# A change to a kernel

A Trainium2 kernel in raw Bass. Each change is traced through the code before it is run; then its result is given, and at the end why.

## The inputs

From the reference program:

~~~python
kernel_name = 'mk_cond_resid_d2_seqx_r8_54c99b'
~~~

The reference program's inputs, by name, type and shape:

~~~text
x: float32 [64, 32, 512]
itok_B_8_3872: int32 [64]
itok_B_2_6: int32 [64]
L0_cond_log_dt: float32 [32]
L0_cond_C: float32 [32, 64, 2]
L0_cond_log_A_real: float32 [32, 64]
L0_cond_A_imag: float32 [32, 64]
L0_cond_D: float32 [32]
L1_cond_W_gate: float32 [1376, 512]
L1_cond_W_up: float32 [1376, 512]
L1_cond_W_down: float32 [512, 1376]
L1_cond_A_gate: float32 [1, 16, 16, 512]
L1_cond_B_gate: float32 [1, 16, 1376, 16]
L1_cond_A_up: float32 [1, 16, 16, 512]
L1_cond_B_up: float32 [1, 16, 1376, 16]
L1_cond_A_down: float32 [1, 16, 16, 1376]
L1_cond_B_down: float32 [1, 16, 512, 16]
~~~

## The kernel

This version passes the check below. Parts that the changes do not touch are left out, as marked.

~~~python
from contextlib import ExitStack
import concourse.bass as bass
from concourse import mybir
F32 = mybir.dt.float32
F32R = mybir.dt.float32r
I32 = mybir.dt.int32
ALU = mybir.AluOpType
ACT = mybir.ActivationFunctionType
P = 128
NB, NH, NL = 64, 32, 512
KB = NL // P
NM = 64
NF = 1376
FB = -(-NF // P)
Q = 32
FLAST = NF - (FB - 1) * P
R = 16
BT = 4
NT = NB // BT
LR = BT * R
CH = [(0, 512), (512, 512), (1024, NF - 1024)]
NC = len(CH)
BLK = [(0, 4), (4, 4), (8, 3)]
WG = 2 * NF
AW = KB * 2 * R
DW = FB * R
DA_W = 288
DB_W = NL - DA_W
RC = 4
PAIRS = NH // 2
PA, PB = 32, 16
HG = 8
NG = NH // HG
LOG2E, LN2_HI = 1.4426950408889634, 0.693359375
LN2_LO = 0.6931471805599453 - LN2_HI
PI = 3.141592653589793
PI_HI = 3.140625
PI_LO = PI - PI_HI
MAGIC = 12582912.0
ABS_BITS = 0x7FFFFFFF
# ... lines 41 to 44 left out
def program(nc, xT, xr, wgu, wd, atab, dtab, btab, bdtab, prm, lens, idx, out):
    top = ExitStack()
    with top:
        def sem(name):
            return top.enter_context(nc.semaphore(name))
        def sb(scope, name, shape, dt=F32):
            return scope.enter_context(nc.sbuf_tensor(name, shape, dt))
        xrow = nc.dram_tensor("xrow", (2 * P, NL), F32, kind="Internal")
        hrow = nc.dram_tensor("hrow", (FB * P, P), F32, kind="Internal")
        kpad = nc.dram_tensor("kpad", (NH, P + NL), F32, kind="Internal")
        w_hi = sb(top, "w_hi", [P, KB, WG], F32R)
        with ExitStack() as landing:
            w_raw = sb(landing, "w_raw", [P, KB, WG])
        w_lo = sb(top, "w_lo", [P, KB, WG], F32R)
        x = sb(top, "x", [P, NH, KB, NB])
        ident = sb(top, "ident", [P, P])
        amask = sb(top, "amask", [P, BT])
# ... lines 62 to 67 stand in the diff
            ab = sb(pk, "ab", [P, 2, HG, PA + PB])
            e1 = sb(pk, "e1", [P, 2, HG, PA + PB])
            e2 = sb(pk, "e2", [P, 2, HG, PA])
            gg = sb(pk, "gg", [P, NG, HG, PA + PB])
            small = sb(pk, "small", [P, 37, NH])
            lvec = sb(pk, "lvec", [P, PA + PB])
# ... lines 74 to 80 left out
        a_gu = sb(top, "a_gu", [P, KB * 2, BT, R])
        a_raw = sb(top, "a_raw", [P, BT, AW])
        ad_raw = sb(top, "ad_raw", [P, BT, DW])
# ... lines 84 to 93 left out
        x_hi = sb(top, "x_hi", [P, KB, P], F32R)
        x_lo = sb(top, "x_lo", [P, KB, P], F32R)
        with ExitStack() as pa:
            with ExitStack() as pz:
                zeros = sb(pz, "zeros", [NH, P])
            toep = sb(pa, "toep", [P, RC, 2, NL])
            um = sb(pa, "um", [P, RC, 2 * KB * NB])
            lmask = sb(pa, "lmask", [P, KB, NB], I32)
            k_sb = sb(pa, "k_sb", [PA, NG, HG, PB])
        bd_spl = sb(top, "bd_spl", [P, NL], F32R)
        h_act = sb(top, "h_act", [P, 512])
        spare = sb(top, "spare", [P, 1])
        y_sb = sb(top, "y_sb", [P, NL])
        h_sq = sb(top, "h_sq", [P, 512])
        x_sq = sb(top, "x_sq", [P, NL])
        h_raw = [sb(top, f"h_raw{i}", [P, 4, P]) for i in range(2)]
        t_m = sb(top, "t_m", [P, NH, BT])
        t_hi = sb(top, "t_hi", [P, P], F32R)
        t_lo = sb(top, "t_lo", [P, P], F32R)
# ... lines 113 to 119 left out
        ps_da = top.enter_context(nc.psum_tensor("ps_da", [P, 512], F32))
        ps_db = top.enter_context(nc.psum_tensor("ps_db", [P, 512], F32))
        ps_x = [top.enter_context(nc.psum_tensor(f"ps_x{i}", [P, 512], F32)) for i in range(2)]
# ... lines 123 to 127 left out
        prm_in, len_in, idx_in = sem("prm_in"), sem("len_in"), sem("idx_in")
        x_in = [sem(f"x_in{g}") for g in range(NG)]
        consts, ident_s, amask_ok, amaskw_ok, amask_ps, amaskt_ok = (
            sem("consts"), sem("ident_s"), sem("amask_ok"), sem("amaskw_ok"), sem("amask_ps"), sem("amaskt_ok"))
# ... lines 132 to 142 stand in the diff
        a_in = sem("a_in")
        ag_ok = sem("ag_ok")
        b_in, d_in = sem("b_in"), sem("d_in")
        bd_in = sem("bd_in")
        b_hi, b_lo = sem("b_hi"), sem("b_lo")
        bd_hi, bd_lo = sem("bd_hi"), sem("bd_lo")
        ad_hi, ad_lo = sem("ad_hi"), sem("ad_lo")
        xt_ok, xhi_ok, xlo_ok = sem("xt_ok"), sem("xhi_ok"), sem("xlo_ok")
        a_ps, tm_ok, thi_ok, tlo_ok = sem("a_ps"), sem("tm_ok"), sem("thi_ok"), sem("tlo_ok")
        g_ps, u_ps, silu_ok, act_ok = sem("g_ps"), sem("u_ps"), sem("silu_ok"), sem("act_ok")
# ... lines 153 to 158 stand in the diff
                                                   sem("tdlo_ok"))
        y_ps, y_ok, y_out = sem("y_ps"), sem("y_ok"), sem("y_out")
        def wait(eng, s, v):
            if not isinstance(v, int) or v > 0:
# ... lines 163 to 172 left out
        for c in range(NC):
            for kb in range(KB):
# ... lines 175 to 183 left out
        w_in = [sem(f"w_in{n}") for n in range(len(pieces))]
        w_top, w_rem_pool, w_rem_dve = sem("w_top"), sem("w_rem_pool"), sem("w_rem_dve")
        DT, NAR, DAR, DAI = 8, 9, 10, 11
        def taps_rows(g):
            return bass.AP(tensor=kpad, offset=g * HG * (P + NL) + P, ap=[[PB, PA], [P + NL, HG], [1, PB]])
        def shifted_taps(pair):
            return bass.AP(tensor=kpad, offset=pair * (2 * (P + NL)) + 1, ap=[[1, P], [P + NL, 2], [1, NL]])
        block = top.enter_context(nc.Block())
        @block.sync
        def _(sp):
# ... lines 194 to 199 left out
                             xT[:, h0 * w:(h0 + nh) * w]).then_inc(x_in[g], 16)
            def store_taps(g):
                sp.wait_ge(k_ready, g + 1)
                sp.dma_start(taps_rows(g), k_sb[:, g, :, :]).then_inc(k_out[g], 16)
# ... lines 204 to 210 stand in the diff
                sp.dma_start(um[:, slot, :], xr[bass.ds(pair * P, P), :]).then_inc(um_in[slot], 16)
            def indices(a, q):
                return [sp.value_load(idx_sb[0:1, bass.ds((2 * a + q) * BT + b, 1)], min_val=0, max_val=15)
                        for b in range(BT)]
            def load_a(t, ids):
                wait(sp, ag_ok, t)
                for b in range(BT):
                    src = atab[bass.ds(ids[b], 1), :, :].rearrange("a p n -> (a p) n")
                    sp.dma_start(a_raw[:, b, :], src).then_inc(a_in, 16)
            def load_ad(t, ids):
                wait(sp, ad_lo, t)
                for b in range(BT):
                    src = dtab[bass.ds(ids[b], 1), :, :].rearrange("a p n -> (a p) n")
                    sp.dma_start(ad_raw[:, b, :], src).then_inc(d_in, 16)
# ... lines 225 to 229 left out
            for pair in range(RC):
                load_um(pair, pair, True)
            load_x(0, 0)
            load_x(0, 1)
            for n in range(2 * KB):
                load_piece(n)
# ... lines 236 to 242 stand in the diff
                    load_x(1, pair)
            load_x(2, 0)
            store_taps(1)
            load_x(2, 1)
            for pair in range(RC, 2 * RC):
                load_um(pair, pair - RC, False)
                load_toep(pair, pair - RC, 1)
                if pair >= RC + 2:
                    store_taps(pair - RC)
                    load_x(3, pair - RC - 2)
            def load_b(t, ids):
                wait(sp, u_ps, NC * t)
                for up in range(2):
                    for b in range(BT):
                        src = btab[bass.ds(ids[b], 1), up * R:(up + 1) * R, :].rearrange("a r n -> (a r) n")
                        sp.dma_start(b_raw[up * LR + b * R:up * LR + (b + 1) * R, :], src).then_inc(b_in, 16)
            def load_bd(t, ids):
                wait(sp, bd_lo, t)
                for b in range(BT):
                    src = bdtab[bass.ds(ids[b], 1), :, :].rearrange("a r n -> (a r) n")
                    sp.dma_start(bd_raw[b * R:(b + 1) * R, :], src).then_inc(bd_in, 16)
            def store_x(t, slot):
                sp.wait_ge(xsq_ok, t + 1)
                for part in range(P // Q):
                    src = x_sq[part * Q:(part + 1) * Q, :].rearrange("q (k j p) -> q k j p", p=Q, k=KB)
                    into = bass.AP(tensor=xrow, offset=slot * P * NL + part * Q,
                                   ap=[[NL, Q], [P, KB], [Q * NL, P // Q], [1, Q]])
                    sp.dma_start(into, src).then_inc(xrow_out, 16)
            def load_y(t, slot, into):
                wait(sp, y_out, 16 * t)
                sp.dma_start(into, xrow.ap()[slot * P:(slot + 1) * P, :]).then_inc(y_in, 16)
# ... lines 274 to 289 left out
            def store_h(t, c):
                col, w = CH[c]
                sp.wait_ge(hsq_ok, NC * t + c + 1)
                for part in range(P // Q):
                    rows = x_sq if c == 1 else h_sq
                    src = rows[part * Q:(part + 1) * Q, 0:w].rearrange("q (f t) -> q f t", t=Q)
                    into = bass.AP(tensor=hrow, offset=col * P + part * Q, ap=[[P, Q], [Q * P, w // Q], [1, Q]])
                    sp.dma_start(into, src).then_inc(h_out[c], 16)
            def load_h(t, c):
# ... lines 299 to 301 left out
                src = bass.AP(tensor=hrow, offset=f0 * P * P, ap=[[P, P], [P * P, full], [1, P]])
                sp.dma_start(h_raw[c % 2][:, 0:full, :], src).then_inc(h_in[c], 16)
# ... lines 304 to 307 left out
            def body(a, q, k, last):
# ... lines 309 to 325 left out
                if last:
                    sp.wait_ge(htlo_ok, (NC + 1) * t)
# ... lines 328 to 341 left out
        def _(pool):
            nc.gpsimd.memset(zeros[:, :], 0.0).then_inc(consts, 1)
            nc.gpsimd.iota(lvec[:, 0:PA], pattern=[[PB, PA]], base=0, channel_multiplier=0,
                           allow_small_or_imprecise_dtypes=True).then_inc(consts, 1)
            nc.gpsimd.iota(lvec[:, PA:PA + PB], pattern=[[1, PB]], base=0, channel_multiplier=0,
                           allow_small_or_imprecise_dtypes=True).then_inc(consts, 1)
# ... lines 348 to 353 stand in the diff
                                    pattern=[[-1, P]], channel_multiplier=1).then_inc(ident_s, 1)
            nc.gpsimd.memset(amask[:, :], SCALE).then_inc(amask_ok, 1)
            pool.wait_ge(amask_ok, 1)
            for h in range(2):
                v = amask[h * LR:(h + 1) * LR, :]
                nc.gpsimd.affine_select(out=v, in_=v, compare_op=ALU.is_ge, fill=0.0, base=0,
                                        pattern=[[-R, BT]], channel_multiplier=1).then_inc(amask_ok, 1)
            pool.wait_ge(amask_ok, 3)
            for h in range(2):
                v = amask[h * LR:(h + 1) * LR, :]
                nc.gpsimd.affine_select(out=v, in_=v, compare_op=ALU.is_ge, fill=0.0, base=R - 1,
                                        pattern=[[R, BT]], channel_multiplier=-1).then_inc(amask_ok, 1)
            def rem_part(n):
                pool.wait_ge(w_top, n + 1)
                nc.gpsimd.tensor_tensor(pieces[n][3], pieces[n][1], pieces[n][2].bitcast(F32),
# ... lines 369 to 375 stand in the diff
            pool.wait_ge(a_in, 16 * BT)
            pack_a(0)
            def body(a, q, k, last):
                if not last:
                    t = 2 * a + q + 1
# ... lines 381 to 391 stand in the diff
        def _(act):
            def top_part(n):
                act.wait_ge(w_in[n], 16)
                nc.scalar.copy(pieces[n][2], pieces[n][1]).then_inc(w_top, 1)
            def magnitudes(g):
                for h in range(g * HG, (g + 1) * HG):
                    ins = nc.scalar.activation(gg[:, g, h - g * HG, :], lvec[:, :], ACT.Exp, scale=small[:, DAR, h:h + 1])
                ins.then_inc(mag_done, 1)
            def trig(g):
# ... lines 401 to 404 left out
                nc.scalar.activation(e1[0:NM, s, :, :], ab[0:NM, s, :, :], ACT.Sin, bias=half_pi[0:NM, :],
                                     scale=-1.0).then_inc(trig_done, 1)
                nc.scalar.activation(e1[NM:P, s, :, :], rr[NM:P, s, :, :], ACT.Sin).then_inc(trig_done, 1)
                nc.scalar.activation(e2[0:NM, s, :, :], rr[0:NM, s, :, 0:PA], ACT.Sin).then_inc(trig_done, 1)
                nc.scalar.activation(e2[NM:P, s, :, :], ab[NM:P, s, :, 0:PA], ACT.Sin, bias=half_pi[NM:P, :],
                                     scale=-1.0).then_inc(trig_done, 1)
            act.wait_ge(amask_ok, 5)
            nc.scalar.copy(amask_w[:, :, :], amask[0:LR, :].unsqueeze(1).broadcast_to([LR, NH, BT])).then_inc(amaskw_ok, 1)
            act.wait_ge(consts, 5)
            act.wait_ge(dar_ok, 1)
            magnitudes(0)
            act.wait_ge(ang_in, 1)
            nc.scalar.activation(small[:, 16, :], small[:, 14, :], ACT.Sin).then_inc(ang_out, 1)
# ... lines 418 to 425 stand in the diff
            trig(2)
            for n in range(2, 4):
                top_part(n)
            trig(3)
            for n in range(4, 2 * KB):
# ... lines 431 to 437 stand in the diff
                wait(act, u_ps, NC * t)
                nc.scalar.copy(b_top[:, :], b_raw[:, :]).then_inc(b_hi, 1)
            def ht_hi_part(t, c):
                f0, nf = BLK[c]
                raw, full = h_raw[c % 2], nf if c < NC - 1 else nf - 1
                act.wait_ge(h_in[c], 16 * (1 + nf - full) * (t + 1))
                wait(act, down_ps, NC * (t - 1) + c + 1)
# ... lines 445 to 447 left out
            def turned_hi_part(c):
                f0, nf = BLK[c]
                ps, full = ps_turn[c], nf if c < NC - 1 else nf - 1
                act.wait_ge(ht_ps, c + 1)
                nc.scalar.copy(ht_hi[:, f0:f0 + full, :],
                               ps[:, 0:full * P].rearrange("p (f t) -> p f t", t=P)).then_inc(hthi_ok, 1)
                if full < nf:
                    nc.scalar.copy(ht_hi[0:FLAST, f0 + full, :], ps[0:FLAST, full * P:nf * P]).then_inc(hthi_ok, 1)
            def ad_hi_part(t):
                act.wait_ge(d_in, 16 * BT * (t + 1))
                wait(act, down_ps, NC * t)
                nc.scalar.copy(wd_hi[:, :, NL:NL + LR].rearrange("p f (b r) -> p f b r", r=R),
                               ad_raw[:, :, :].rearrange("p b (f r) -> p f b r", r=R)).then_inc(ad_hi, 1)
            def bd_hi_part(t):
                act.wait_ge(bd_in, 16 * BT * (t + 1))
                wait(act, y_ps, t)
                nc.scalar.copy(bd_spl[0:LR, :], bd_raw[:, :]).then_inc(bd_hi, 1)
            def body(a, q, k, last):
                t = 2 * a + q
                def silu(c):
                    n = NC * t + c
                    act.wait_ge(g_ps, n + 1)
# ... lines 470 to 515 left out
            nc.scalar.copy(x_hi[:, :, 0:(NH - 4) * BT], xt[:, :, 0:(NH - 4) * BT]).then_inc(x0_hi, 1)
            act.wait_ge(xt_ok, 2)
            nc.scalar.copy(x_hi[:, :, (NH - 4) * BT:P], xt[:, :, (NH - 4) * BT:P]).then_inc(xhi_ok, 1)
            act.wait_ge(k_ready, NG)
# ... lines 520 to 525 left out
            td_hi_part(NT - 1)
        @block.vector
        def _(dve):
            count = [0]
# ... lines 530 to 539 stand in the diff
                return small[:, i:i + n, :]
            V = nc.vector
            def exp_parts(src, at, n, beside=None):
                def step(ins, i):
                    chain(ins, True, beside, i)
                q_, s_, r_, k_ = sm(at, n), sm(at + n, n), sm(at + 2 * n, n), sm(at + 3 * n, n)
                step(V.tensor_scalar(r_, src, 88.0, -87.0, ALU.min, ALU.max), 0)
                step(V.tensor_scalar(s_, r_, LOG2E, MAGIC + 127.0, ALU.mult, ALU.add), 1)
                step(V.tensor_scalar(k_, s_, MAGIC + 127.0, None, ALU.subtract), 2)
                step(V.tensor_scalar(s_.bitcast(I32), s_.bitcast(I32), 23, None, ALU.logical_shift_left), 3)
                step(V.scalar_tensor_tensor(out=r_, in0=k_, scalar=-LN2_HI, in1=r_, op0=ALU.mult, op1=ALU.add), 4)
                step(V.scalar_tensor_tensor(out=r_, in0=k_, scalar=-LN2_LO, in1=r_, op0=ALU.mult, op1=ALU.add), 5)
                step(V.tensor_scalar(q_, r_, 1 / 5040, None, ALU.mult), 6)
# ... lines 553 to 558 stand in the diff
            step(V.memset(sgn[NM:P, :], -1.0), False)
            prm_ = lambda i, n=1: prm_sb[:, i:i + n, :]
            dve.wait_ge(prm_in, 16)
            AI2, C1AI, C0AI, N2, WR, WI, U = 22, 23, 24, 25, 26, 27, 28
            def mode_step(i):
                C0, C1, AI = prm_(3), prm_(4), prm_(2)
                ops = (lambda: V.tensor_tensor(sm(AI2), AI, AI, ALU.mult),
# ... lines 566 to 580 stand in the diff
                       lambda: V.tensor_tensor(sm(WI), sm(WI), sm(N2), ALU.mult),
                       lambda: V.tensor_scalar(sm(U), sm(WR), sgn[:, :], 2.0, ALU.mult, ALU.mult),
                       lambda: V.tensor_scalar(sm(U + 1), sm(WI), sgn[:, :], -2.0, ALU.mult, ALU.mult),
# ... lines 584 to 590 stand in the diff
                                   op1=ALU.mult).then_inc(dar_ok, 1)
            step(V.tensor_tensor(sm(DAI), prm_(2), sm(DT), ALU.mult))
            dve.wait_ge(consts, 5)
            def phase_step(g, i):
                s = g % 2
                hs = slice(g * HG, (g + 1) * HG)
                shape = [P, HG, PA + PB]
                t_, r_, a_ = th[:, s], rr[:, s], ab[:, s]
                if i > 0:
                    dve.wait_ge(phase_done, 5 * g + i)
                if i == 0:
                    ins = V.tensor_tensor(r_, small[:, DAI, hs].unsqueeze(2).broadcast_to(shape),
                                          lvec[:, :].unsqueeze(1).broadcast_to(shape), ALU.mult)
                elif i == 1:
                    ins = V.tensor_scalar(t_, r_, 1 / PI, MAGIC, ALU.mult, ALU.add)
                elif i == 2:
                    ins = V.tensor_scalar(a_, t_, MAGIC, None, ALU.subtract)
                elif i == 3:
                    ins = V.scalar_tensor_tensor(out=r_, in0=a_, scalar=-PI_HI, in1=r_, op0=ALU.mult, op1=ALU.add)
                elif i == 4:
                    ins = V.scalar_tensor_tensor(out=r_, in0=a_, scalar=-PI_LO, in1=r_, op0=ALU.mult, op1=ALU.add)
                else:
                    ins = V.tensor_scalar(a_.bitcast(I32), r_.bitcast(I32), ABS_BITS, None, ALU.bitwise_and)
                ins.then_inc(phase_done if i < 5 else trig_in, 1)
            def phases(g, first=0):
                for i in range(first, 6):
                    phase_step(g, i)
            def length_mask_step(i):
                if i == 0:
                    dve.wait_ge(len_in, 16)
                    V.tensor_copy(len_f[:, :], len_i[:, :]).then_inc(mask_done, 1)
                elif i <= KB:
                    if i == 1:
# ... lines 624 to 652 stand in the diff
            products = sm(PROD, 4).rearrange("p (g c) h -> p g c h", g=2)
            step(V.tensor_tensor(sm(25, 2), products[:, :, 0, :], products[:, :, 1, :], ALU.add))
            def taps(g):
                dve.wait_ge(k_ps, g + 1)
                step(V.tensor_copy(k_sb[:, g, :, :], ps_k[g % 2][0:PA, 0:HG * PB].rearrange("a (h b) -> a h b", b=PB)))
                V.scalar_tensor_tensor(out=k_sb[0:1, g, :, 0], in0=k_sb[0:1, g, :, 0], scalar=1.0,
                                       in1=prm_sb[0:1, 5, g * HG:(g + 1) * HG], op0=ALU.add,
                                       op1=ALU.add).then_inc(k_ready, 1)
            def tables(g):
                s = g % 2
                hs = slice(g * HG, (g + 1) * HG)
# ... lines 664 to 669 stand in the diff
                dve.wait_ge(trig_done, 4 * g + 4)
                w_ = ab[:, s, :, 0:PA]
                step(V.tensor_tensor(w_, c1[:, :, 0:PA], pr, ALU.mult), False)
                step(V.tensor_tensor(c2, c2, pi_, ALU.mult))
                step(V.tensor_tensor(c2, c2, w_, ALU.add))
                V.tensor_tensor(c2, c2, g_[:, :, 0:PA], ALU.mult).then_inc(tab_ready, 1)
                V.tensor_tensor(c1[:, :, PA:], c1[:, :, PA:], g_[:, :, PA:], ALU.mult).then_inc(tab_ready, 1)
            def add_conv(pair):
                dve.wait_ge(conv_ps, pair + 1)
                dve.wait_ge(x_in[2 * pair // HG], 32)
                V.copy_predicated(x[:, 2 * pair:2 * pair + 2, :, :].rearrange("p h k b -> p h (k b)"),
                                  lmask[:, :, :].rearrange("p k b -> p (k b)").unsqueeze(1).broadcast_to([P, 2, KB * NB]),
                                  ps_c[pair % RC][:, :].rearrange("p (h n) -> p h n", h=2)).then_inc(x1_ok, 1)
# ... lines 683 to 689 left out
            def rem_part(n):
                dve.wait_ge(w_top, n + 1)
                V.tensor_tensor(pieces[n][3], pieces[n][1], pieces[n][2].bitcast(F32),
                                ALU.subtract).then_inc(w_rem_dve, 1)
# ... lines 694 to 717 left out
            def x_lo_part(t):
                dve.wait_ge(xhi_ok, t + 1)
                V.tensor_tensor(x_lo[:, :, :], xt[:, :, :], x_hi[:, :, :].bitcast(F32),
                                ALU.subtract).then_inc(xlo_ok, 1)
# ... lines 722 to 725 left out
            def b_lo_part(t):
                dve.wait_ge(b_hi, t + 1)
                V.tensor_tensor(b_rem[:, :], b_raw[:, :], b_top[:, :].bitcast(F32), ALU.subtract).then_inc(b_lo, 1)
            def ad_lo_part(t):
                dve.wait_ge(ad_hi, t + 1)
                cols = lambda w: w[:, :, NL:NL + LR].rearrange("p f (b r) -> p f b r", r=R)
                V.tensor_tensor(cols(wd_lo), ad_raw[:, :, :].rearrange("p b (f r) -> p f b r", r=R),
                                cols(wd_hi).bitcast(F32), ALU.subtract).then_inc(ad_lo, 1)
            def bd_lo_part(t):
                dve.wait_ge(bd_hi, t + 1)
                V.tensor_tensor(bd_spl[LR:P, :], bd_raw[:, :], bd_spl[0:LR, :].bitcast(F32),
                                ALU.subtract).then_inc(bd_lo, 1)
# ... lines 738 to 740 left out
            def finish(t, y, da, db):
# ... lines 742 to 746 left out
                V.tensor_tensor(y[:, 0:DA_W], y[:, 0:DA_W], da[:, 0:DA_W], ALU.add).then_inc(y_ok, 1)
                V.tensor_tensor(y[:, DA_W:NL], y[:, DA_W:NL], db[:, 0:DB_W], ALU.add).then_inc(y_ok, 1)
            def ht_lo_part(t, c, turned=False):
# ... lines 750 to 752 left out
                dve.wait_ge(hthi_ok, (NC + 1) * t + c + 1 + (c == NC - 1))
                V.tensor_tensor(ht_lo[:, f0:f0 + full, :], raw[:, 0:full, :], ht_hi[:, f0:f0 + full, :].bitcast(F32),
                                ALU.subtract).then_inc(htlo_ok, 1)
                if full < nf:
                    V.tensor_tensor(ht_lo[0:FLAST, f0 + full, :], raw[0:FLAST, full, :],
                                    ht_hi[0:FLAST, f0 + full, :].bitcast(F32), ALU.subtract).then_inc(htlo_ok, 1)
# ... lines 759 to 764 left out
            def body(a, q, k, last):
# ... lines 766 to 794 left out
                V.tensor_tensor(t_m[:, :, :], ps_x[1][:, 0:P].rearrange("p (h b) -> p h b", b=BT),
                                amask[:, :].unsqueeze(1).broadcast_to([P, NH, BT]), ALU.mult).then_inc(tm_ok, 1)
                dve.wait_ge(thi_ok, t + 1)
                V.tensor_tensor(t_lo[:, :], t_m[:, :, :].rearrange("p h b -> p (h b)"), t_hi[:, :].bitcast(F32),
                                ALU.subtract).then_inc(tlo_ok, 1)
# ... lines 800 to 803 left out
                if k > 0:
                    bd_lo_part(t - 1)
                    ht_lo_part(t - 1, 2)
                if k == 0:
# ... lines 808 to 819 stand in the diff
                if not last:
                    square_x(t + 1)
                if k > 0:
                    td_m_part(t - 1, ps_db)
                if k > 0 and not last:
# ... lines 825 to 827 left out
            def first_x_lo(h0, h1):
                cols = slice(h0 * BT, h1 * BT)
                return V.tensor_tensor(x_lo[:, :, cols], xt[:, :, cols], x_hi[:, :, cols].bitcast(F32),
                                       ALU.subtract)
# ... lines 832 to 836 left out
            select_conv(PAIRS - 1, 0, BT).then_inc(x0_sel, 1)
# ... lines 838 to 840 left out
            select_conv(PAIRS - 1, BT, NB).then_inc(x1_ok, 1)
# ... lines 842 to 853 left out
        def _(pe):
            T = nc.tensor
            def taps(g):
                s = g % 2
                pe.wait_ge(tab_ready, 2 * g + 2)
                if g >= 2:
                    pe.wait_ge(k_ready, g - 1)
                for h in range(HG):
                    last = T.matmul(ps_k[s][0:PA, h * PB:(h + 1) * PB], e2[:, s, h, :], e1[:, s, h, PA:PA + PB],
                                    start=True, stop=True)
# ... lines 864 to 874 stand in the diff
                                        v, start=(d == 0), stop=(d == KB - 1))
                last.then_inc(conv_ps, 1)
            pe.wait_ge(amaskw_ok, 1)
            pe.wait_ge(ident_s, 2)
            T.transpose(ps_x[1][:, 0:LR], amask_w[:, :, :].rearrange("p h b -> p (h b)"),
# ... lines 880 to 888 left out
            for pair in range(RC, PAIRS):
                conv(pair)
            def lora_a(t):
                pe.wait_ge(ag_ok, t + 1)
# ... lines 893 to 895 left out
                else:
                    pe.wait_ge(act_ok, NC * t)
                for kb in range(KB):
                    w = a_gu[:, 2 * kb:2 * kb + 2, :, :].rearrange("p g b r -> p (g b r)")
                    ins = T.matmul(ps_x[1][:, 0:P], w, xt[:, kb, :], start=(kb == 0), stop=(kb == KB - 1))
                ins.then_inc(a_ps, 1)
            def down(f, bank, into):
                rows = P if f < FB - 1 else FLAST
                ps, c0, c1 = ((into[0], 0, DA_W), (into[1], DA_W, NL + LR))[bank]
                for hs, ws in ((ht_hi, wd_hi), (ht_hi, wd_lo), (ht_lo, wd_hi)):
                    ins = T.matmul(ps[:, 0:c1 - c0], hs[0:rows, f, :], ws[0:rows, f, c0:c1],
# ... lines 907 to 909 left out
            def down_chunk(t, c):
                pe.wait_ge(htlo_ok, (NC + 1) * t + c + 1 + (c == NC - 1))
                if c < NC - 1:
                    for f in range(BLK[c][0], BLK[c][0] + BLK[c][1]):
                        for bank in range(2):
                            ins = down(f, bank, (ps_da, ps_db))
                else:
                    for f in range(BLK[c][0], FB):
                        ins = down(f, 1, (ps_da, ps_db))
                    ins.then_inc(ad_ps, 1)
                    for f in range(BLK[c][0], FB):
                        ins = down(f, 0, (ps_da, ps_db))
                ins.then_inc(down_ps, 1)
            def transpose_td(t):
                pe.wait_ge(td_ok, t + 1)
                T.transpose(ps_x[0][:, 0:P], td_m[:, :, :].rearrange("p a r -> p (a r)"), ident[:, :]).then_inc(td_ps, 1)
            def down_lora(t, into):
                pe.wait_ge(tdlo_ok, t + 1)
                pe.wait_ge(bd_lo, t + 1)
                for ts, end in ((td_hi, False), (td_lo, True)):
                    T.matmul(into[0][:, 0:DA_W], ts[:, :], bd_spl[:, 0:DA_W], start=False, stop=end)
                    ins = T.matmul(into[1][:, 0:DB_W], ts[:, :], bd_spl[:, DA_W:NL], start=False, stop=end,
                                   skip_group_check=True)
                ins.then_inc(y_ps, 1)
            def lora_b(t, c):
# ... lines 935 to 939 left out
                gate.then_inc(g_ps, 1)
                up.then_inc(u_ps, 1)
            def transpose_act(t, c):
                f0, nf = BLK[c]
                pe.wait_ge(act_ok, NC * t + c + 1)
                for f in range(nf):
                    rows = P if f0 + f < FB - 1 else FLAST
                    ins = T.transpose(ps_turn[c][0:rows, f * P:(f + 1) * P], h_act[:, f * P:f * P + rows], ident[:, :])
                ins.then_inc(ht_ps, 1)
            def body(a, q, k, last):
                t = 2 * a + q
                def base(c, up):
                    w = CH[c][1]
                    ps = (ps_up if up else ps_gate)[c]
                    col = chunk_col(c, up)
                    if k == 0 and not up:
                        pe.wait_ge(w_rem_pool, (c + 1) * KB)
                    if c == 0 and not up:
                        if k == 0:
                            pe.wait_ge(x0_lo, 1)
                        pe.wait_ge(xlo_ok, t + 1)
                    if k > 0 and not up:
                        pe.wait_ge(act_ok, NC * (t - 1) + c + 1)
                    if c == 2 and up:
# ... lines 964 to 971 stand in the diff
                base(0, 1)
                base(1, 0)
                if k > 1:
                    down_lora(t - 2, (ps_da, ps_db))
# ... lines 976 to 982 stand in the diff
                    lora_b(t, c)
                if k > 0:
                    pe.wait_ge(w_rem_dve, len(pieces) - NP_POOL)
# ... lines 986 to 988 left out
                    for c in range(NC):
                        down_chunk(t - 1, c)
                        if last:
# ... lines 992 to 994 left out
            pe.wait_ge(htlo_ok, (NC + 1) * end + 1)
# ... lines 996 to 998 left out
            pe.wait_ge(htlo_ok, (NC + 1) * end + 2)
# ... lines 1000 to 1005 left out
            pe.wait_ge(htlo_ok, (NC + 1) * NT)
            for f in range(8, FB):
                ins = down(f, 1, z)
            ins.then_inc(ad_ps, 1)
            for f in range(8, FB):
                ins = down(f, 0, z)
            ins.then_inc(down_ps, 1)
            transpose_td(end)
            down_lora(end, z)
def kernel(x, itok_B_8_3872, itok_B_2_6, L0_cond_log_dt, L0_cond_C, L0_cond_log_A_real, L0_cond_A_imag, L0_cond_D,
# ... lines 1016 to 1032 left out
    a_gu = np.stack([a_g, a_u], axis=1).transpose(0, 4, 3, 1, 2).reshape(n_ad, P, KB * 2 * R)
# ... lines 1034 to 1047 left out
    ins = [nc.dram_tensor(k, v.shape, mybir.dt.from_np(v.dtype), kind="ExternalInput").ap() for k, v in arrays.items()]
# ... lines 1049 to 1053 left out
~~~

## The check

Each version is built for the chip and then run in the instruction-level simulator with its race detector on. The run must end, and the outputs must be finite and agree with the reference within bounds. A version can fail by a data race, a semaphore race, a deadlock, NaN or inf, wrong values, a read of memory that it has not written, or a refusal by the build. The simulator fills memory that was never written with NaN and refuses most reads of bytes that still belong to an earlier tile.

## Change 1, to the kernel above

~~~diff
--- before.py
+++ after.py
@@ -62,6 +62,7 @@
         amask_w = sb(top, "amask_w", [LR, NH, BT])
         amask_t = sb(top, "amask_t", [P, LR])
         idx_sb = sb(top, "idx_sb", [1, NB], I32)
+        zero = sb(top, "zero", [P, 1])
         with ExitStack() as pk:
             th = sb(pk, "th", [P, 2, HG, PA + PB])
             rr = sb(pk, "rr", [P, 2, HG, PA + PB])
@@ -132,11 +133,13 @@
         dar_ok = sem("dar_ok")
         phase_done, mask_done = sem("phase_done"), sem("mask_done")
         steps = sem("steps")
+        scaled = sem("scaled")
         mag_done, trig_in, trig_done = sem("mag_done"), sem("trig_in"), sem("trig_done")
         ang_in, ang_out, tab_ready = sem("ang_in"), sem("ang_out"), sem("tab_ready")
         k_ps, k_ready, zero_out = sem("k_ps"), sem("k_ready"), sem("zero_out")
         k_out = [sem(f"k_out{g}") for g in range(NG)]
         toep_in = [sem(f"toep_in{i}") for i in range(RC)]
+        toep_half = sem("toep_half")
         um_in = [sem(f"um_in{i}") for i in range(RC)]
         conv_ps, x1_ok = sem("conv_ps"), sem("x1_ok")
         x0_hi, x0_lo, x0_sel = sem("x0_hi"), sem("x0_lo"), sem("x0_sel")
@@ -153,6 +156,8 @@
         hsq_ok, ht_ps, hthi_ok, htlo_ok = sem("hsq_ok"), sem("ht_ps"), sem("hthi_ok"), sem("htlo_ok")
         h_in = [sem(f"h_in{c}") for c in range(NC)]
         h_out = [sem(f"h_out{c}") for c in range(NC)]
+        base_ps = sem("base_ps")
+        zero_ok = sem("zero_ok")
         ad_ps = sem("ad_ps")
         xsq_ok, xrow_out, y_in, y_last = sem("xsq_ok"), sem("xrow_out"), sem("y_in"), sem("y_last")
         down_ps, td_ok, td_ps, tdhi_ok, tdlo_ok = (sem("down_ps"), sem("td_ok"), sem("td_ps"), sem("tdhi_ok"),
@@ -204,7 +209,12 @@
             def load_toep(pair, slot, group):
                 sp.wait_ge(k_out[group], 16)
                 wait(sp, conv_ps, pair - RC + 1)
-                sp.dma_start(toep[:, slot, :, :], shifted_taps(pair)).then_inc(toep_in[slot], 16)
+                if pair == 0:
+                    for h in range(2):
+                        sp.dma_start(toep[:, slot, h, :], shifted_taps(pair)[:, h, :]).then_inc(
+                            toep_half if h == 0 else toep_in[slot], 16)
+                else:
+                    sp.dma_start(toep[:, slot, :, :], shifted_taps(pair)).then_inc(toep_in[slot], 16)
             def load_um(pair, slot, first):
                 if not first:
                     sp.wait_ge(conv_ps, pair - RC + 1)
@@ -236,7 +246,6 @@
             sp.wait_ge(idx_in, 16)
             ids0 = indices(0, 0)
             sp.wait_ge(zero_out, 16)
-            store_taps(0)
             for pair in range(RC):
                 load_toep(pair, pair, 0)
                 if pair < 2:
@@ -348,6 +357,7 @@
             nc.gpsimd.iota(lcol[:, :], pattern=[[P, KB]], base=0, channel_multiplier=1,
                            allow_small_or_imprecise_dtypes=True).then_inc(consts, 1)
             nc.gpsimd.memset(half_pi[:, :], PI / 2).then_inc(consts, 1)
+            nc.gpsimd.memset(zero[:, :], 0.0).then_inc(zero_ok, 1)
             nc.gpsimd.memset(ident[:, :], 0.0).then_inc(ident_s, 1)
             pool.wait_ge(ident_s, 1)
             nc.gpsimd.affine_select(out=ident[:, :], in_=ident[:, :], compare_op=ALU.not_equal, fill=1.0, base=0,
@@ -369,7 +379,9 @@
                                         ALU.subtract).then_inc(w_rem_pool, 1)
             def pack_a(t):
                 src = a_raw[:, :, :].rearrange("p b (k r) -> p k b r", r=R)
-                nc.gpsimd.tensor_copy(a_gu[:, :, :, :], src).then_inc(ag_ok, 1)
+                none = zero[:, :].unsqueeze(2).unsqueeze(3).broadcast_to([P, KB * 2, BT, R])
+                nc.gpsimd.tensor_tensor(a_gu[:, :, :, :], src, none, ALU.subtract).then_inc(ag_ok, 1)
+            pool.wait_ge(zero_ok, 1)
             pool.wait_ge(k_ready, NG)
             for n in range(NP_POOL):
                 rem_part(n)
@@ -381,11 +393,11 @@
                     pool.wait_ge(xsq_ok, t)
                     pool.wait_ge(xlo_ok, t)
                     pool.wait_ge(a_ps, t)
-                    pool.wait_ge(a_in, 16 * BT * (t + 1))
                     pool.wait_ge(x1_ok, PAIRS)
                     nc.gpsimd.tensor_copy(xt[:, :, :].rearrange("p k (h b) -> p k h b", b=BT),
                                           x[:, :, :, bass.ds(t * BT, BT)].rearrange("p h k b -> p k h b")
                                           ).then_inc(xt_ok, 1)
+                    pool.wait_ge(a_in, 16 * BT * (t + 1))
                     pack_a(t)
             tiles(pool, body)
         @block.scalar
@@ -418,8 +430,11 @@
             nc.scalar.activation(small[:, 17, :], small[:, 15, :], ACT.Sin, bias=half_pi[:, :],
                                  scale=-1.0).then_inc(ang_out, 1)
             trig(0)
-            for g in range(1, NG):
-                magnitudes(g)
+            magnitudes(1)
+            magnitudes(2)
+            act.wait_ge(k_ready, 1)
+            act.dma_start(taps_rows(0), k_sb[:, 0, :, :]).then_inc(k_out[0], 16)
+            magnitudes(3)
             trig(1)
             for n in range(0, 2):
                 top_part(n)
@@ -431,7 +446,7 @@
                 top_part(n)
             def x_hi_part(t):
                 act.wait_ge(xt_ok, t + 2)
-                act.wait_ge(g_ps, NC * (t - 1) + 1)
+                act.wait_ge(base_ps, t)
                 nc.scalar.copy(x_hi[:, :, :], xt[:, :, :]).then_inc(xhi_ok, 1)
             def b_hi_part(t):
                 act.wait_ge(b_in, 16 * 2 * BT * (t + 1))
@@ -530,10 +545,18 @@
             def chain(ins, now, beside=None, i=0):
                 count[0] += 1
                 ins.then_inc(steps, 1)
+                mine = count[0]
                 if beside is not None:
                     beside(i)
                 if now:
-                    dve.wait_ge(steps, count[0])
+                    dve.wait_ge(steps, mine)
+            def behind(done, back):
+                if len(done) >= back:
+                    dve.wait_ge(steps, done[-back])
+            def side(ins, done):
+                count[0] += 1
+                ins.then_inc(steps, 1)
+                done.append(count[0])
             def step(ins, now=True):
                 chain(ins, now)
             def sm(i, n=1):
@@ -553,6 +576,7 @@
                 for i, c in enumerate((1 / 720, 1 / 120, 1 / 24, 1 / 6, 1 / 2, 1.0), 7):
                     step(V.scalar_tensor_tensor(out=q_, in0=q_, scalar=c, in1=r_, op0=ALU.add, op1=ALU.mult), i)
                 return q_, s_
+            half_done, residue_done = [], []
             def stt(o, i, i0, s, i1, op0, op1):
                 step(V.scalar_tensor_tensor(out=sm(o), in0=sm(i0), scalar=s, in1=i1, op0=op0, op1=op1))
             step(V.memset(sgn[0:NM, :], 1.0), False)
@@ -566,15 +590,15 @@
                        lambda: V.tensor_tensor(sm(C1AI), C1, AI, ALU.mult),
                        lambda: V.tensor_tensor(sm(C0AI), C0, AI, ALU.mult))
                 if i < len(ops):
-                    step(ops[i](), False)
+                    side(ops[i](), residue_done)
             def residue_step(i):
                 C0, C1 = prm_(3), prm_(4)
                 ops = (lambda: V.tensor_tensor(sm(N2), sm(NAR), sm(NAR), ALU.mult),
+                       lambda: V.tensor_tensor(sm(WR), C0, sm(NAR), ALU.mult),
                        lambda: V.tensor_tensor(sm(N2), sm(N2), sm(AI2), ALU.add),
+                       lambda: V.tensor_tensor(sm(WI), C1, sm(NAR), ALU.mult),
                        lambda: V.reciprocal(sm(N2), sm(N2)),
-                       lambda: V.tensor_tensor(sm(WR), C0, sm(NAR), ALU.mult),
                        lambda: V.tensor_tensor(sm(WR), sm(C1AI), sm(WR), ALU.subtract),
-                       lambda: V.tensor_tensor(sm(WI), C1, sm(NAR), ALU.mult),
                        lambda: V.scalar_tensor_tensor(out=sm(WI), in0=sm(WI), scalar=-1.0, in1=sm(C0AI), op0=ALU.mult,
                                                       op1=ALU.subtract),
                        lambda: V.tensor_tensor(sm(WR), sm(WR), sm(N2), ALU.mult),
@@ -584,7 +608,8 @@
                        lambda: V.tensor_scalar(sm(U + 2), sm(WI), -2.0, None, ALU.mult),
                        lambda: V.tensor_scalar(sm(U + 3), sm(WR), -2.0, None, ALU.mult))
                 if i < len(ops):
-                    step(ops[i](), False)
+                    behind(residue_done, 2)
+                    side(ops[i](), residue_done)
             q_, s_ = exp_parts(prm_(0, 2), 0, 2, mode_step)
             step(V.scalar_tensor_tensor(out=sm(8, 2), in0=q_, scalar=1.0, in1=s_, op0=ALU.add, op1=ALU.mult))
             V.scalar_tensor_tensor(out=sm(DAR), in0=sm(NAR), scalar=-1.0, in1=sm(DT), op0=ALU.mult,
@@ -624,29 +649,55 @@
                         dve.wait_ge(mask_done, 1)
                     V.tensor_scalar(lmask[:, i - 1, :], len_f[:, :], lcol[:, i - 1:i], None,
                                     ALU.is_gt).then_inc(mask_done, 1)
-            beside = lambda i: phase_step(0, i)
-            chain(V.tensor_scalar(sm(12), sm(DAI), 0.5, None, ALU.mult), True, beside, 0)
-            chain(V.tensor_scalar(sm(13), sm(12), 1 / PI, MAGIC, ALU.mult, ALU.add), True, beside, 1)
-            chain(V.tensor_scalar(sm(13), sm(13), MAGIC, None, ALU.subtract), True, beside, 2)
-            chain(V.scalar_tensor_tensor(out=sm(14), in0=sm(13), scalar=-PI_HI, in1=sm(12), op0=ALU.mult, op1=ALU.add),
-                  True, beside, 3)
-            chain(V.scalar_tensor_tensor(out=sm(14), in0=sm(13), scalar=-PI_LO, in1=sm(14), op0=ALU.mult, op1=ALU.add),
-                  True, beside, 4)
-            V.tensor_scalar(sm(15).bitcast(I32), sm(14).bitcast(I32), ABS_BITS, None, ALU.bitwise_and).then_inc(ang_in, 1)
-            phase_step(0, 5)
+            def half_step(i):
+                behind(half_done, 1)
+                ops = (lambda: V.tensor_scalar(sm(12), sm(DAI), 0.5, None, ALU.mult),
+                       lambda: V.tensor_scalar(sm(13), sm(12), 1 / PI, MAGIC, ALU.mult, ALU.add),
+                       lambda: V.tensor_scalar(sm(13), sm(13), MAGIC, None, ALU.subtract),
+                       lambda: V.scalar_tensor_tensor(out=sm(14), in0=sm(13), scalar=-PI_HI, in1=sm(12), op0=ALU.mult,
+                                                      op1=ALU.add),
+                       lambda: V.scalar_tensor_tensor(out=sm(14), in0=sm(13), scalar=-PI_LO, in1=sm(14), op0=ALU.mult,
+                                                      op1=ALU.add))
+                if i < len(ops):
+                    side(ops[i](), half_done)
+                else:
+                    V.tensor_scalar(sm(15).bitcast(I32), sm(14).bitcast(I32), ABS_BITS, None,
+                                    ALU.bitwise_and).then_inc(ang_in, 1)
+            def beside(i):
+                if i < 6:
+                    half_step(i)
+                    phase_step(0, i)
+                else:
+                    residue_step(2 * i - 12)
+                    residue_step(2 * i - 11)
             dve.wait_ge(dar_ok, 1)
-            q_, s_ = exp_parts(sm(DAR), 0, 1, residue_step)
+            q_, s_ = exp_parts(sm(DAR), 0, 1, beside)
             SI, CO, EM, S2, C2, SC, XR, YI, PROD = 16, 17, 4, 19, 18, 21, 5, 6, 32
+            dve.wait_ge(steps, count[0])
             dve.wait_ge(ang_out, 2)
+            e1_0, e2_0, g_0 = e1[:, 0], e2[:, 0], gg[:, 0]
+            def signs(i):
+                dve.wait_ge(mag_done, 1)
+                V.scalar_tensor_tensor(out=g_0.bitcast(I32), in0=th[:, 0].bitcast(I32), scalar=31, in1=g_0.bitcast(I32),
+                                       op0=ALU.logical_shift_left, op1=ALU.bitwise_xor).then_inc(scaled, 1)
+            def scaled_e1(i):
+                dve.wait_ge(trig_done, 2)
+                dve.wait_ge(scaled, 1)
+                V.tensor_tensor(e1_0, e1_0, g_0, ALU.mult).then_inc(tab_ready, 1)
+            def scaled_e2(i):
+                dve.wait_ge(trig_done, 4)
+                V.tensor_tensor(e2_0, e2_0, g_0[:, :, 0:PA], ALU.mult).then_inc(scaled, 1)
             step(V.tensor_tensor(sm(EM), q_, s_, ALU.mult), False)
             step(V.tensor_tensor(sm(S2), sm(SI), sm(SI), ALU.mult), False)
-            step(V.tensor_tensor(sm(SC), sm(SI), sm(CO), ALU.mult))
+            chain(V.tensor_tensor(sm(SC), sm(SI), sm(CO), ALU.mult), True, signs)
             step(V.scalar_tensor_tensor(out=sm(EM), in0=s_, scalar=-1.0, in1=sm(EM), op0=ALU.add, op1=ALU.add), False)
             step(V.tensor_scalar(sm(C2), sm(S2), -2.0, 1.0, ALU.mult, ALU.add), False)
             step(V.tensor_scalar(sm(SC), sm(SC), 2.0, None, ALU.mult))
             step(V.tensor_tensor(sm(XR), sm(C2), sm(EM), ALU.mult), False)
-            step(V.scalar_tensor_tensor(out=sm(YI), in0=sm(EM), scalar=1.0, in1=sm(SC), op0=ALU.add, op1=ALU.mult))
-            step(V.scalar_tensor_tensor(out=sm(XR), in0=sm(S2), scalar=-2.0, in1=sm(XR), op0=ALU.mult, op1=ALU.add))
+            chain(V.scalar_tensor_tensor(out=sm(YI), in0=sm(EM), scalar=1.0, in1=sm(SC), op0=ALU.add, op1=ALU.mult),
+                  True, scaled_e1)
+            chain(V.scalar_tensor_tensor(out=sm(XR), in0=sm(S2), scalar=-2.0, in1=sm(XR), op0=ALU.mult, op1=ALU.add),
+                  True, scaled_e2)
             step(V.tensor_tensor(sm(PROD, 4).rearrange("p (g c) h -> p g c h", g=2),
                                  sm(XR, 2).unsqueeze(1).broadcast_to([P, 2, 2, NH]),
                                  sm(U, 4).rearrange("p (g c) h -> p g c h", g=2), ALU.mult))
@@ -664,6 +715,12 @@
                 t_, g_, c1, c2 = th[:, s], gg[:, g], e1[:, s], e2[:, s]
                 pr = small[:, 25, hs].unsqueeze(2).broadcast_to([P, HG, PA])
                 pi_ = small[:, 26, hs].unsqueeze(2).broadcast_to([P, HG, PA])
+                if g == 0:
+                    step(V.tensor_tensor(ab[:, 0, :, 0:PA], c1[:, :, 0:PA], pr, ALU.mult), False)
+                    dve.wait_ge(scaled, 2)
+                    step(V.tensor_tensor(c2, c2, pi_, ALU.mult))
+                    V.tensor_tensor(c2, c2, ab[:, 0, :, 0:PA], ALU.add).then_inc(tab_ready, 1)
+                    return
                 dve.wait_ge(mag_done, g + 1)
                 step(V.scalar_tensor_tensor(out=g_.bitcast(I32), in0=t_.bitcast(I32), scalar=31, in1=g_.bitcast(I32),
                                             op0=ALU.logical_shift_left, op1=ALU.bitwise_xor))
@@ -808,12 +865,12 @@
                     x_lo_part(t + 1)
                 for c in range(NC):
                     gated(c)
+                    if c == 2 and k > 0 and not last:
+                        x_lo_part(t + 1)
                     if last:
                         ht_lo_part(t, c, True)
                     else:
                         square_h(c)
-                if k > 0 and not last:
-                    x_lo_part(t + 1)
                 if k == 0:
                     for n in range(NP_GU + 3, NP_GU + 6):
                         rem_part(n)
@@ -864,11 +921,13 @@
                 last.then_inc(k_ps, 1)
             def conv(pair):
                 slot = pair % RC
-                pe.wait_ge(toep_in[slot], 16 * (pair // RC) + 16)
+                pe.wait_ge(toep_half if pair == 0 else toep_in[slot], 16 * (pair // RC) + 16)
                 pe.wait_ge(um_in[slot], 16 * (pair // RC) + 16)
                 wait(pe, x1_ok, pair - RC + 1)
                 for h in range(2):
                     at = h * KB * NB
+                    if pair == 0 and h == 1:
+                        pe.wait_ge(toep_in[0], 16)
                     for d in range(KB):
                         v = um[:, slot, h * KB * NB:h * KB * NB + (KB - d) * NB]
                         last = T.matmul(ps_c[slot][:, at + d * NB:at + KB * NB], toep[:, slot, h, d * P:(d + 1) * P],
@@ -964,8 +1023,9 @@
                         pe.wait_ge(tm_ok, t + 1)
                     for kb in range(KB):
                         for xs, ws in ((x_hi, w_hi), (x_hi, w_lo), (x_lo, w_hi)):
-                            T.matmul(ps[:, 0:w], xs[:, kb, :], ws[:, kb, col:col + w],
-                                     start=(kb == 0 and xs is x_hi and ws is w_hi), stop=False)
+                            ins = T.matmul(ps[:, 0:w], xs[:, kb, :], ws[:, kb, col:col + w],
+                                           start=(kb == 0 and xs is x_hi and ws is w_hi), stop=False)
+                    return ins
                 base(0, 0)
                 if k > 1:
                     transpose_td(t - 2)
@@ -976,7 +1036,7 @@
                 base(1, 1)
                 lora_a(t)
                 base(2, 0)
-                base(2, 1)
+                base(2, 1).then_inc(base_ps, 1)
                 pe.wait_ge(tlo_ok, t + 1)
                 pe.wait_ge(b_lo, t + 1)
                 for c in range(NC):
~~~

### Trace

1. Hunks in order.
- `zero` [P,1] in SBUF, top scope. New semaphores `scaled`, `toep_half`, `base_ps`, `zero_ok`.
- `load_toep`: pair 0 is split in two DMAs on `toep_half` and `toep_in[0]`. `store_taps(0)` leaves SP.
- Pool: memset of `zero`; `pack_a` becomes a subtract; the `a_in` wait moves below the `xt` copy.
- ACT: DMA of `k_sb` group 0 into `kpad` after `k_ready` 1, with `magnitudes(3)` behind it. `x_hi_part` waits on `base_ps`.
- DVE: `chain` waits on `mine`; `behind` and `side` are added; residue ops are reordered; half-angle and phase steps run inside the second `exp_parts`; group 0 tables are partly scaled early; `x_lo_part(t + 1)` moves before `square_h(2)`.
- PE: `conv(0)` waits in halves; `base` returns its last matmul.

2. `pack_a`: are the operands legal and written? `zero[:, :].unsqueeze(2).unsqueeze(3)` is [128,1,1,1], broadcast to [128,8,4,16]. The view of `a_raw` has k = 128/16 = 8, b = 4, r = 16, and `a_gu` has the same shape. Three free dims in a `tensor_tensor` also occur in `ad_lo_part`. All operands are SBUF fp32, and v − 0 is v. The memset of `zero` raises `zero_ok`, and `pool.wait_ge(zero_ok, 1)` stands before the first `pack_a(0)`. Each partition of `zero` is also written and read by the same Q7 core. Growth is 4 bytes per partition before any padding; the full sum cannot be formed from the printed lines.

3. Pool body: can `xt` or `a_gu` be overwritten early? The copy keeps the waits on `xsq_ok` t, `xlo_ok` t, `a_ps` t and `x1_ok`. `pack_a(t)` still follows `a_ps` >= t, so `lora_a(t-1)` is done with `a_gu`, and `a_in` >= 64(t+1) still precedes the read of `a_raw`.

4. Store of taps by ACT. `taps(0)` on DVE copies `k_sb[:, 0]`, waits through `step`, then fixes row 0 and raises `k_ready` to 1. ACT waits for 1 and issues the DMA, which brings `k_out[0]` to 16. SP in `load_toep(0..3)` waits for that 16. Does it collide with the zero store? `taps_rows` starts at column P of each row and covers 32·16 = 512 columns. The zero source is [NH,P], which fits the left P columns, though its DMA line is left out. SP still waits `zero_out` 16 before any toeplitz read. An ACT-issued plain DMA is HWDGE, which the Trainium skill's DMA page allows.

5. Could that ACT wait close a cycle? `k_ready` 1 needs `k_ps` 1, which needs `tab_ready` 2, which needs `trig_done` 4 and `mag_done` 1. ACT issues `magnitudes(0)`, both angle sines and `trig(0)` before the wait. `trig(1)` comes after it, so DVE must reach `taps(0)` before any wait on `trig_done` 8 in `tables(1)`. The DVE sequence of those calls is among left-out lines; nothing printed puts `tables(1)` first.

6. `conv(0)`. h = 0 reads `toep[:, 0, 0]` after `toep_half` 16. h = 1 waits `toep_in[0]` 16. `conv(4)` waits 16·1+16 = 32: 16 from pair 0's second half plus 16 from pair 4. Pair 4's DMA waits `conv_ps` 1, so it cannot supply the first 16. Each semaphore has one DMA in flight. `shifted_taps(pair)[:, h, :]` is [128,512], like its destination. `conv(12)` waits 64, which four loads give.

7. `steps` counting. Every increment is from DVE, a strict FIFO queue. `mine` is the main op's own number, so the wait covers the main op even when side ops follow. `behind` uses recorded numbers of the same counter.

8. Half-angle steps, i = 0..5. i=0 reads DAI, waited by `step`. Each later one waits the previous number. i=5 waits for i=4's `sm(14)`, writes `sm(15)` and raises `ang_in`; ACT then reads 14 and 15. `phase_step(0, i)` waits `phase_done` i as before, and its fifth op raises `trig_in`. The exponential uses slots 0..3, disjoint from 12..15.

9. Residue steps. `exp_parts` has indices 0..12; for 6..12 the pairs 2i−12 and 2i−11 give 0..13, and there are 13 ops, 0..12. The back distance is 2. Op 2 (N2+AI2) needs op 0: waited. Op 4 (reciprocal) needs 2: waited. Op 5 needs 1. Op 6 needs 3. Op 7 needs 5 and 4: waits 5. Op 8 needs 6. Op 9 needs 7. Ops 10 and 11 need 8: op 10 waits exactly 8. Op 12 needs 7. AI2, C1AI, C0AI are three older entries, finished before DT is. After the call, `dve.wait_ge(steps, count[0])` covers U..U+3.

10. Group 0 tables. `signs` waits `mag_done` 1; `th[:, 0]` finished under the phase waits. `scaled_e1` waits `trig_done` 2, the two e1 halves, and `scaled` 1. `scaled_e2` waits `trig_done` 4 and reads `g_0`, already covered. In `tables(0)`, is `c1` complete? The wait for the XR op, issued after `scaled_e1`, covers it by order. `ab` may be overwritten since trig_done 4 passed. `c2` waits `scaled` 2. The next step wait covers both the `ab` product and `c2`. `tab_ready` gets 1 from `scaled_e1` and 1 from the last add, so `2 * g + 2` still holds. Algebra: g(c1·pr) + g(c2·pi) equals the old product, and the c1 tail is scaled once.

11. Slots in that chain: EM 4, XR 5, YI 6, SC 21, C2 18, S2 19. SC is waited before doubling; XR and EM before YI finishes; YI's own wait precedes the XR update, and XR's wait precedes PROD. No stale read.

12. `x_hi_part(t)`: `base_ps` reaches t when the last `x_lo`/`w_hi` matmul of `base(2, 1)` in tile t−1 completes. Matmuls complete in order, so all reads of `x_hi` and `x_lo` for t−1 are over; `lora_a` reads `xt`. `return ins` is outside the loops and binds in every call. `x_lo_part` waits `xhi_ok` t+1, which inherits this.

13. The moved `x_lo_part(t + 1)`: does ACT need `square_h(2)` of tile t before `x_hi_part(t+1)`? It would through `ht_hi_part(t, 2)`, which waits `h_in`. DVE takes `ht_lo_part(t - 1, 2)` in the next tile, which places its ACT partner late too, but ACT's order is left out. On the printed lines, `gated(2)` precedes it and `base_ps` t+1 is earlier on PE than `u_ps`. No cycle is visible.

14. Weighing. No race, stale operand or count mismatch was found. The riskiest new access is the `behind(residue_done, 2)` chain, closed because each operand's producer is at least two ops back. The remaining risk lies in the cross-engine orders of steps 5 and 13, both deadlocks if adverse. The forecast is that the version should pass.

Verdict before the run: it passes the check (chance of passing: 84 in 100).

### Result

The version passed the check. It also gave the right result on a Trainium2 chip.

## Why change 1 passed

A near version read memory that it had not written, or went out of bounds:

~~~text
RuntimeError: Attempt to read data for sbuf tensor zero (id: 50) accessed memory that's potentially conflicting with
  - toep (line 51, 
~~~

From that version to this one:

~~~diff
--- before.py
+++ after.py
@@ -63,4 +63,5 @@
         amask_t = sb(top, "amask_t", [P, LR])
         idx_sb = sb(top, "idx_sb", [1, NB], I32)
+        zero = sb(top, "zero", [P, 1])
         with ExitStack() as pk:
             th = sb(pk, "th", [P, 2, HG, PA + PB])
@@ -104,5 +105,4 @@
         h_act = sb(top, "h_act", [P, 512])
         spare = sb(top, "spare", [P, 1])
-        zero = sb(top, "zero", [P, 1])
         y_sb = sb(top, "y_sb", [P, NL])
         h_sq = sb(top, "h_sq", [P, 512])
~~~

The easiest place to break was the address of `zero`. The `Pool` memset writes it once, early, and every `pack_a` reads it, so its bytes must stay untouched throughout.

In the passing version `zero = sb(top, "zero", [P, 1])` stands before `with ExitStack() as pk:`, and neither `pk` nor `pa` can then reuse its space. The earlier scope, `landing`, does not reach it either: `w_raw` and `w_lo` have the same size, so `w_lo` takes up what `w_raw` frees.

The near version declares `zero` after `spare`, when the `pa` scope has closed. By the declarations, `bd_spl` and `h_act` (2048 bytes per partition each) and `spare` come first, while `toep` spans 4·2·512·4 = 16384 bytes from the start of `pa`. So `zero` falls inside `toep`. The toeplitz DMAs follow the memset's early place in the program, and `pack_a` then reads. The message names exactly this pair: a read of `zero` conflicting with `toep`. `zero_ok` orders the read after the memset but does not keep `toep` off the bytes.

The deciding rule comes from the code's scopes and the message: a tensor allocated after a scope closes may share that scope's bytes, so a constant that lands on them and is written before their last use need not survive.

The trace in hindsight. The forecast was right, but no step examined where `zero` is placed. Step 2 closed on the memset and `zero_ok`, and never asked whether a scoped tensor shares those bytes; step 14 then ranked the `behind` chain as riskiest. Step 8 is false in "its fifth op raises `trig_in`": `phase_step` has six ops, indices 0 to 5, and the sixth does, while the first five raise `phase_done`. The recount of steps 6 and 9 holds. Steps 4, 5 and 13 rested partly on left-out lines; the pass settles their doubts about the zero store and about deadlock in this version.

To carry over. When a change adds a constant that is written early and read late in a kernel with scoped SBUF allocation, check that its declaration stands before any scope whose tensors are written between those two points, or that a tensor declared before it takes up what that scope frees, as well as that a semaphore orders the write before the read.
